# A change to a kernel

A Trainium2 kernel in Tile for eight cores. Each change is traced through the code before it is run; then its result is given, and at the end why.

## The inputs

From the reference program:

~~~python
kernel_name = 'mk_adaln_d1_jaxref_r8_d1f5a4'
~~~

The reference program's inputs, by name, type and shape, before any split over the cores:

~~~text
L0_attn_x: bfloat16 [2, 1024, 256]
L0_attn_Wq: bfloat16 [256, 2048]
L0_attn_bq: bfloat16 [2048]
L0_attn_Wk: bfloat16 [256, 512]
L0_attn_bk: bfloat16 [512]
L0_attn_Wv: bfloat16 [256, 512]
L0_attn_bv: bfloat16 [512]
L0_attn_Wo: bfloat16 [2048, 256]
L0_attn_bo: bfloat16 [256]
L0_ffn_w_gate: bfloat16 [256, 8]
L0_ffn_w1: bfloat16 [8, 256, 512]
L0_ffn_w3: bfloat16 [8, 256, 512]
L0_ffn_w2: bfloat16 [8, 512, 256]
L0_c: bfloat16 [2, 256]
L0_wmod: bfloat16 [256, 1536]
~~~

## The kernel

This version passes the check below.

~~~python
import numpy as np
import ml_dtypes
import concourse.bass as bass
from concourse import mybir
BF = mybir.dt.bfloat16
F32 = mybir.dt.float32
AF = mybir.ActivationFunctionType
ALU = mybir.AluOpType
AX = mybir.AxisListType.X
NH, NKV, HD, E, T, HALO = 16, 4, 128, 256, 256, 64
TL = T + HALO
NEXP = 8
NEG = -1e30
ORDER = """
5 6 7 8 9 10 11 12 13 14 15 16 17 18 19 20 21 22 23 24 25 26 0 27 28 1 29 30 31 32 2 84 33 34 35 77 36 86 37 38 39 85
40 88 41 42 43 90 44 87 89 45 91 78 46 92 47 81 93 48 49 94 50 51 3 52 83 53 54 4 55 97 82 96 56 98 57 95 58 59 101
102 100 99 60 104 61 62 103b 63 64 65 66 67 68 69 70 80 71 72 196 79 113 197b 73 74 75 114 76 105 199b 148 106 225
118b 149b 107 138 226b 227 109 117b 139 153 167 152 228b 140 115 108 141b 168 142 121 110 116 170 111 143 169 229 112b
122b 177 171 230 175 120 119b 178b 204 172b 176 125 231 182b 181 205 146 180 126 263 147 209b 179 198 264 206 127 200
128 173 151b 123 265 174b 130 144 201 129 233 145b 202 267 150b 183 131 207b 266 124b 132 184 268 203 210 154 188 211b
234 208 186 235 187 155 133 185 269 134 157 270 212 158 189 232 159 135 190 213 156 271 136 276 160 272 161 214 191
217 277 273 215 236 137 192 216 274b 162 279 238 278 289 163 280 218 281 193 237b 164 219 194 290 302 165b 294 220 291
282 221 292 166 283 303 293 222 295 195 307 223b 296 306 284 304 224 285 305 308 297 343 309 239 286 298 275 240 310
287 241 299 311 242 300 312 243 244 288 313 301 245 246 247 314 248 249b 250 315 346 251 316 347 348 259 252 317 352
253 260 349 254 353 354 255 358 318 256 319 257 320 359 355 360 350 258 321 261 323 361 364 325 262 339 351 366 365
340 356 367 370 357 371 372 341 362 342 373 344 376 377 363 378 368 379 382 369 383 345 384 374 385 387 375 388 389
322 380 324b 386 390 326 397 381 327 328 398 392 399 329 335 403 393 330 400 404 405 331 391 394 332 406 409 401 333
395 411 334 336 410 396 337 415 338 412 416 417 402 407 418 421 408 422 423 413 424 427 414 428 429 419 430 433 420
425 435 434 426 431 436 438 432 439 440 437 450 442 441 443 451 444 446 452 445 447 448 449 453 454 455 456
"""
PARTS = (1, 2)
PIECES = ((0, slice(0, 128), 0), (1, slice(0, 64), 1), (1, slice(64, 128), 2))
NACC = 6
QT = ("mm", "yp")
GT = {"ga": "pt", "gb": "yp"}
GBREL = 35000
NWARM = 72
def input_shard_spec():
    return {
        "L0_attn_x": ("core_a", None, None),
        "L0_c": ("core_a", None),
    }
def _tables():
    bf = ml_dtypes.bfloat16
    m = np.arange(64)
    freq = 1.0 / 10000.0 ** (2.0 * m / HD)
    t = np.arange(TL)
    ang = freq[:, None] * t[None, :]
    cos = np.repeat(np.cos(ang), 2, axis=0)
    sin = np.repeat(np.sin(ang), 2, axis=0)
    sc = 1.0 / np.sqrt(HD)
    ident = np.eye(128)
    J = np.zeros((128, 128))
    for i in range(64):
        J[2 * i, 2 * i + 1] = -1.0
        J[2 * i + 1, 2 * i] = 1.0
    tab = np.concatenate([ident, J.T, cos, sin, cos[:, HALO:] * sc, sin[:, HALO:] * sc], 1)
    r = np.arange(128)[:, None] % 32
    c = np.arange(96)[None, :]
    ok = (c >= r) & (c <= r + 64)
    mk = [np.where(ok & (c >= lo), 0.0, NEG) for lo in (0, 32, 64)]
    base = np.concatenate([mk[0]] * 4, 1)
    first = np.concatenate([mk[2], mk[1], mk[0], mk[0]], 1)
    variants = np.stack([first, base, base, base], 0)
    return tab.astype(bf), base.astype(bf), variants.astype(bf)
class _Sched:
    def __init__(self, caps):
        self.caps, self.tasks, self.writers, self.users, self.tag = caps, [], {}, {}, {}
        self.sec = ""
    def add(self, opts, r=(), w=(), tag=None, nalloc=1, rel=0.0, bias=0.0):
        deps = set()
        for n in r:
            deps.update(self.writers[n])
        i = len(self.tasks)
        alloc = []
        for n in w:
            if tag is not None and n in w[:nalloc]:
                self.tag[n] = tag
                alloc.append(n)
            self.writers.setdefault(n, []).append(i)
        for n in (*r, *w):
            if n in self.tag:
                self.users.setdefault(n, set()).add(i)
        nm = "".join(c for c in str(w[0]) if c.isalnum())
        self.tasks.append(dict(name=nm, rd=[n for n in r if n in self.tag], opts=opts, deps=deps, alloc=alloc, rel=rel, w=w, bias=bias, sec=self.sec))
        return i
    def order(self, text):
        for w in text.split():
            k = "abc".find(w[-1])
            yield self.tasks[int(w if k < 0 else w[:-1])]["opts"][max(k, 0)][2]
def _pe(cols, k=1):
    return k * max(30.0, cols * 0.5128)
def _dve(n, rate=1.0, ptr=0):
    return 66.0 + n / 0.96 / rate + 60.0 * ptr
def _act(n, ptr=0, sb=False, acc=0):
    return (93.0 if sb else 51.0) + n * 0.8333 + 93.0 * ptr + 93.0 * acc
def _pool(n):
    return 140.0 + 1.89 * n
def kernel(tc, ins, outs):
    nc = tc.nc
    tab_np, mask_np, mvar_np = _tables()
    tab_d = nc.inline_tensor(tab_np, name="k_tab")
    mask_d = nc.inline_tensor(mask_np, name="k_mask")
    mvar_d = nc.inline_tensor(mvar_np, name="k_mvar")
    x = ins["L0_attn_x"]
    out = outs[0]
    with tc.tile_pool(name="w", bufs=1) as wp, \
            tc.tile_pool(name="act", bufs=1) as ap, \
            tc.tile_pool(name="rot", bufs=3) as rp, \
            tc.tile_pool(name="ps", bufs=1, space=bass.MemoryType.PSUM) as pp:
        pid = nc.sync.partition_id()
        pos = pid % 4
        own = pos * T
        hal = (pos * T + (1024 - HALO)) % 1024
        cst = wp.tile([128, 256], BF, name="cst")
        rk = wp.tile([128, 2 * TL], BF, name="rk")
        rq = wp.tile([128, 2 * T], BF, name="rq")
        xs = ap.tile([128, 2, E], BF, name="xs")
        xh = ap.tile([64, E], BF, name="xh")
        b1 = wp.tile([20, 128], BF, name="b1")
        b2 = wp.tile([4, 128], BF, name="b2")
        cr = wp.tile([2, 128], BF, name="cr")
        wmod = wp.tile([128, 2, 6 * E], BF, name="wmod")
        wk = wp.tile([128, 2, 512], BF, name="wk")
        wv = wp.tile([128, 2, 512], BF, name="wv")
        wq = wp.tile([128, 2, 2048], BF, name="wq")
        wo = wp.tile([128, NH, E], BF, name="wo")
        wg = wp.tile([128, 2, NEXP], BF, name="wg")
        w1 = wp.tile([128, NEXP, 2, 512], BF, name="w1")
        w3 = wp.tile([128, NEXP, 2, 512], BF, name="w3")
        w2 = wp.tile([128, NEXP, 4, E], BF, name="w2")
        bo = wp.tile([128, E], BF, name="bo")
        msk0 = wp.tile([128, 384], BF, name="msk0")
        msk1 = wp.tile([128, 384], BF, name="msk1")
        wmod_v = ins["L0_wmod"][:, :].rearrange("(k p) n -> p k n", p=128)
        wq_v = ins["L0_attn_Wq"][:, :].rearrange("(k p) n -> p k n", p=128)
        nc.scalar.dma_start(out=cr[:], in_=ins["L0_c"][0, :].rearrange("(k p) -> k p", k=2))
        nc.scalar.dma_start(out=cst[:], in_=tab_d[:, 0:256])
        nc.scalar.dma_start(out=b1[16:20, :], in_=ins["L0_attn_bk"][:].rearrange("(k p) -> k p", p=128))
        nc.scalar.dma_start(out=b2[:], in_=ins["L0_attn_bv"][:].rearrange("(k p) -> k p", p=128))
        nc.sync.dma_start(out=xs[:], in_=x[0, bass.ds(own, T), :].rearrange("(t p) e -> p t e", p=128))
        nc.sync.dma_start(out=xh[:], in_=x[0, bass.ds(hal, HALO), :])
        nc.gpsimd.dma_start(out=b1[0:16, :], in_=ins["L0_attn_bq"][:].rearrange("(k p) -> k p", p=128))
        nc.sync.dma_start(out=wmod[:, :, 0:512], in_=wmod_v[:, :, 0:512])
        nc.sync.dma_start(out=wk[:], in_=ins["L0_attn_Wk"][:, :].rearrange("(k p) n -> p k n", p=128))
        nc.sync.dma_start(out=rk[:], in_=tab_d[:, 256:256 + 2 * TL])
        nc.sync.dma_start(out=wq[:, :, 0:1024], in_=wq_v[:, :, 0:1024])
        nc.sync.dma_start(out=rq[:], in_=tab_d[:, 256 + 2 * TL:])
        nc.sync.dma_start(out=msk0[:], in_=mvar_d[bass.ds(pos, 1), :, :].rearrange("o p n -> (o p) n"))
        nc.sync.dma_start(out=wv[:], in_=ins["L0_attn_Wv"][:, :].rearrange("(k p) n -> p k n", p=128))
        nc.sync.dma_start(out=wq[:, :, 1024:], in_=wq_v[:, :, 1024:])
        nc.sync.dma_start(out=wmod[:, :, 512:1536], in_=wmod_v[:, :, 512:1536])
        nc.sync.dma_start(out=msk1[:], in_=mask_d[:])
        nc.sync.dma_start(out=wo[:], in_=ins["L0_attn_Wo"][:, :].rearrange("(h p) n -> p h n", p=128))
        nc.sync.dma_start(out=bo[:], in_=ins["L0_attn_bo"][:].rearrange("(o p) -> o p", o=1).broadcast_to([128, E]))
        nc.sync.dma_start(out=wg[:], in_=ins["L0_ffn_w_gate"][:, :].rearrange("(k p) n -> p k n", p=128))
        w1v = ins["L0_ffn_w1"][:, :, :].rearrange("e (k p) n -> p e k n", p=128)
        w3v = ins["L0_ffn_w3"][:, :, :].rearrange("e (k p) n -> p e k n", p=128)
        w2v = ins["L0_ffn_w2"][:, :, :].rearrange("e (k p) n -> p e k n", p=128)
        for e in range(NEXP):
            nc.sync.dma_start(out=w1[:, e, :, :], in_=w1v[:, e, :, :])
            nc.sync.dma_start(out=w3[:, e, :, :], in_=w3v[:, e, :, :])
            nc.sync.dma_start(out=w2[:, e, :, :], in_=w2v[:, e, :, :])
        o = 0
        ident = cst[:, 0:128]
        Jt = cst[:, 128:256]
        cosk = rk[:, 0:TL]
        sink = rk[:, TL:2 * TL]
        cosq = rq[:, 0:T]
        sinq = rq[:, T:2 * T]
        wz = wp.tile([128, 128], BF, name="wz")
        nc.vector.memset(wz[:], 0.0)
        ones = wp.tile([1, 128], BF, name="ones")
        nc.vector.memset(ones[:], 1.0)
        eps = wp.tile([128, 4], F32, name="eps")
        nc.vector.memset(eps[:], -0.5)
        S = _Sched({"mm": 2, "sp": 2, "pt": 1, "op": 2, "yp": 1})
        V = {}
        def psum(key, tag, dt=F32):
            V[key] = pp.tile([128, 512 if dt == F32 else 1024], dt, name="p" + tag, tag=tag, bufs=S.caps[tag])
            return V[key]
        D, A_, P_, G_ = "DVE", "ACT", "PE", "POOL"
        vec, act, pe, gps = nc.vector, nc.scalar, nc.tensor, nc.gpsimd
        bc = wp.tile([128, 24], F32, name="bc")
        th = wp.tile([128, 2], F32, name="th")
        sc2 = wp.tile([128, 2], F32, name="sc2")
        scb = wp.tile([128, 2], BF, name="scb")
        scB = wp.tile([128, 2, 128], BF, name="scB")
        modc = wp.tile([128, 8], F32, name="modc")
        xn = ap.tile([128, 3, E], BF, name="xn")
        hT = [ap.tile([128, TL], BF, name=f"hT{k}") for k in range(2)]
        cc2 = wp.tile([128, 2], F32, name="cc2")
        def f_tc():
            pe.transpose(psum("tc", "mm", BF)[:, 0:2], cr[:, :], ident[0:2, 0:2])
        S.add([(P_, 60, f_tc)], w=["tc"], tag="mm", rel=3150, bias=3000)
        S.add([(D, 70, lambda: vec.tensor_copy(cc2[:], V["tc"][:, 0:2]))], r=["tc"], w=["cc2"])
        S.add([(A_, 95, lambda: act.activation(th[:], cc2[:], AF.Tanh, scale=0.5))], r=["cc2"], w=["th"], rel=3750)
        def f_tb():
            tb = psum("tb", "mm", BF)
            pe.transpose(tb[:, 0:20], b1[:, :], ident[0:20, 0:20])
            pe.transpose(tb[:, 20:24], b2[:, :], ident[0:4, 0:4])
        S.add([(P_, 60, f_tb)], w=["tb"], tag="mm", rel=5900)
        S.add([(D, 92, lambda: vec.tensor_copy(bc[:], V["tb"][:, 0:24]))], r=["tb"], w=["bc"])
        def f_warm(i):
            if i == 0:
                psum("warm", "yp")
            pe.matmul(V["warm"][:, 0:128], lhsT=wz[:], rhs=wz[:], start=True, stop=True)
        for i in range(NWARM):
            S.add([(P_, _pe(128), lambda i=i: f_warm(i))], r=[("wm", i - 1)] if i else [], w=["warm", ("wm", i)], tag="yp", rel=800 + 107 * min(i, 42), bias=-5000 * (i > 0))
        S.add([(D, 70, lambda: vec.scalar_tensor_tensor(sc2[:], th[:], 1.0, cc2[:], op0=ALU.add, op1=ALU.mult))],
              r=["th", "cc2"], w=["sc2"])
        S.add([(D, 70, lambda: vec.tensor_scalar(scb[:], sc2[:], 0.5, None, op0=ALU.mult))], r=["sc2"], w=["scb"])
        for k in range(2):
            S.add([(D, 163, lambda k=k: vec.tensor_scalar(scB[:, k, :], ident, 0.0, scb[:, k:k + 1], op0=ALU.mult, op1=ALU.add))],
                  r=["scb"], w=["scB"], bias=-3000, rel=7800)
        def mod_cols(nm, base, dst, rel):
            def f():
                mp = psum(nm, "pt")
                for j in range(4):
                    for k in range(2):
                        pe.matmul(mp[:, j:j + 1], lhsT=wmod[:, k, base + j * 128:base + (j + 1) * 128],
                                  rhs=scb[:, k:k + 1], start=(k == 0), stop=(k == 1))
            S.add([(P_, 230, f)], r=["scb"], w=[nm], tag="pt", rel=rel)
            S.add([(D, 70, lambda: vec.tensor_copy(modc[:, dst:dst + 2], V[nm][:, 0:2]))], r=[nm], w=[nm + "c"])
            S.add([(D, 70, lambda: vec.tensor_scalar(modc[:, dst + 2:dst + 4], V[nm][:, 2:4], 1.0, None, op0=ALU.add))],
                  r=[nm], w=[nm + "c"])
        mod_cols("moda", 0, 0, 5250)
        def ln(src, dst, nm, r, w, rel=0.0):
            p = src.shape[0]
            st = ap.tile([128, 6], F32, name=nm + "st")
            mv = ap.tile([128, 2], F32, name=nm + "mv")
            rs = ap.tile([128, 2], F32, name=nm + "rs")
            S.add([(D, 335, lambda: vec.bn_stats(st[:p, :], src))], r=r, w=[nm + "st"], rel=rel)
            S.add([(D, 75, lambda: vec.bn_aggr(mv[:p, :], st[:p, :]))], r=[nm + "st"], w=[nm + "mv"])
            S.add([(D, 70, lambda: vec.tensor_scalar(rs[:p, 0:1], mv[:p, 1:2], 1e-5, None, op0=ALU.add))], r=[nm + "mv"], w=[nm + "ve"])
            S.add([(G_, 505, lambda: gps.tensor_tensor(rs[:p, 1:2], rs[:p, 0:1], eps[:p, 0:1], op=ALU.pow))], r=[nm + "ve"], w=[nm + "rs"])
            S.add([(D, 256, lambda: vec.tensor_scalar(dst, src, mv[:p, 0:1], rs[:p, 1:2], op0=ALU.subtract, op1=ALU.mult))],
                  r=[nm + "rs", nm + "mv"], w=[w])
        st1 = ap.tile([128, 3, 6], F32, name="st1")
        mv1 = ap.tile([128, 3, 2], F32, name="mv1")
        rs1 = ap.tile([128, 2, 3], F32, name="rs1")
        nc.vector.memset(mv1[:], 1.0)
        tiles = ((xs[:, 0, :], 128), (xs[:, 1, :], 128), (xh[:, :], 64))
        for i, (src, p) in enumerate(tiles):
            S.add([(D, 335, lambda i=i, src=src, p=p: vec.bn_stats(st1[:p, i, :], src))], w=[("st1", i)], rel=4460 if i == 2 else 3830)
            S.add([(D, 75, lambda i=i, p=p: vec.bn_aggr(mv1[:p, i, :], st1[:p, i, :]))], r=[("st1", i)], w=[("mv1", i)])
        MV = [("mv1", i) for i in range(3)]
        for a, b in ((0, 1), (1, 3)):
            S.add([(D, 70, lambda a=a, b=b: vec.tensor_scalar(rs1[:, 0, a:b], mv1[:, a:b, 1], 1e-5, None, op0=ALU.add))], r=MV[a:b], w=[("ve1", a)])
            S.add([(G_, 510, lambda a=a, b=b: gps.tensor_tensor(rs1[:, 1, a:b], rs1[:, 0, a:b], eps[:, a:b], op=ALU.pow))], r=[("ve1", a)], w=[("rs1", a)])
        for i, (src, p) in enumerate(tiles):
            S.add([(D, 256, lambda i=i, src=src, p=p: vec.tensor_scalar(xn[:p, i, :], src, mv1[:p, i, 0:1], rs1[:p, 1, i:i + 1],
                                                                       op0=ALU.subtract, op1=ALU.mult))], r=[("rs1", min(i, 1)), MV[i]], w=[f"xn{i}"])
        for i, p, c0 in ((0, 128, 64), (1, 128, 192), (2, 64, 0)):
            for k in range(2):
                def f(i=i, p=p, c0=c0, k=k):
                    if ("tp", k) not in V:
                        psum(("tp", k), "mm", BF)
                    pe.transpose(V["tp", k][:, c0:c0 + p], xn[0:p, i, k * 128:(k + 1) * 128], ident[0:p, 0:p])
                S.add([(P_, 107, f)], r=[f"xn{i}"], w=[("tp", k)], tag="mm")
        for k in range(2):
            S.add([(A_, _act(TL, 2), lambda k=k: act.activation(hT[k][:], V["tp", k][:, 0:TL], AF.Identity,
                                                                 scale=modc[:, 2 + k:3 + k], bias=modc[:, k:k + 1])),
                   (D, _dve(TL, 1, 2), lambda k=k: vec.tensor_scalar(hT[k][:], V["tp", k][:, 0:TL], modc[:, 2 + k:3 + k],
                                                                     modc[:, k:k + 1], op0=ALU.mult, op1=ALU.add))],
                  r=[("tp", k), "modac"], w=[f"hT{k}"])
        HT = ["hT0", "hT1"]
        kb = ap.tile([128, NKV, TL], BF, name="kb")
        kr = [ap.tile([128, TL], BF, name=f"kr{g}") for g in range(NKV)]
        kj = [ap.tile([128, TL], BF, name=f"kj{g}") for g in range(NKV)]
        tmp = [[ap.tile([128, TL], BF, name=f"kt{g}{j}") for j in range(2)] for g in range(NKV)]
        def kproj(g):
            def f():
                kp = psum(("kp", g), "mm")
                for k in range(2):
                    pe.matmul(kp[:, 0:TL], lhsT=wk[:, k, g * 128:(g + 1) * 128], rhs=hT[k][:], start=(k == 0), stop=(k == 1))
            S.add([(P_, _pe(TL, 2), f)], r=HT, w=[("kp", g)], tag="mm", rel=6100)
            S.add([(A_, _act(TL, 1), lambda: act.activation(kb[:, g, :], V["kp", g][:, 0:TL], AF.Identity, bias=bc[:, 16 + g:17 + g])),
                   (D, _dve(TL, 1, 1), lambda: vec.tensor_scalar(kb[:, g, :], V["kp", g][:, 0:TL], bc[:, 16 + g:17 + g], None, op0=ALU.add))],
                  r=[("kp", g), "bc"], w=[("kb", g)])
            def fj():
                jp = psum(("jp", g), "mm")
                pe.matmul(jp[:, 0:TL], lhsT=Jt, rhs=kb[:, g, :], start=True, stop=True)
            S.add([(P_, _pe(TL), fj)], r=[("kb", g)], w=[("jp", g)], tag="mm")
            S.add([(e, c, lambda e=en: e.tensor_tensor(tmp[g][0][:], kb[:, g, :], cosk, op=ALU.mult))
                   for e, c, en in ((D, _dve(TL, 2), vec), (G_, _pool(TL), gps))], r=[("kb", g)], w=[("kt", g, 0)], rel=6600)
            S.add([(D, _dve(TL), lambda: vec.tensor_tensor(tmp[g][1][:], V["jp", g][:, 0:TL], sink, op=ALU.mult))],
                  r=[("jp", g)], w=[("kt", g, 1)], rel=6600)
            S.add([(e, c, lambda e=en: e.tensor_tensor(kr[g][:], tmp[g][0][:], tmp[g][1][:], op=ALU.add))
                   for e, c, en in ((D, _dve(TL, 2), vec), (G_, _pool(TL), gps))], r=[("kt", g, 0), ("kt", g, 1)], w=[("kr", g)])
            def fj2():
                jr = psum(("jr", g), "mm")
                pe.matmul(jr[:, 0:TL], lhsT=Jt, rhs=kr[g][:], start=True, stop=True)
            S.add([(P_, _pe(TL), fj2)], r=[("kr", g)], w=[("jr", g)], tag="mm")
            S.add([(A_, _act(TL), lambda: act.activation(kj[g][:], V["jr", g][:, 0:TL], AF.Copy, scale=-1.0)),
                   (D, _dve(TL), lambda: vec.tensor_scalar(kj[g][:], V["jr", g][:, 0:TL], -1.0, None, op0=ALU.mult))], r=[("jr", g)], w=[("kj", g)])
        vs = [ap.tile([128, 512], BF, name=f"vs{b}") for b in range(4)]
        def vproj(b):
            def f():
                vp = psum(("vp", b), "op")
                for k in range(2):
                    pe.matmul(vp[:], lhsT=hT[k][:, 64 * b:64 * b + 128], rhs=wv[:, k, :], start=(k == 0), stop=(k == 1))
            S.add([(P_, _pe(512, 2), f)], r=HT, w=[("vp", b)], tag="op", rel=9750)
            S.add([(D, _dve(512), lambda: vec.tensor_copy(vs[b][:], V["vp", b][:])),
                   (A_, _act(512), lambda: act.activation(vs[b][:], V["vp", b][:], AF.Copy))], r=[("vp", b)], w=[("vs", b)])
        qb = [ap.tile([128, 4, T], BF, name=f"qb{g}") for g in range(NKV)]
        QA = [ap.tile([128, 8, 4, 32], BF, name=f"QA{g}") for g in range(NKV)]
        QB = [ap.tile([128, 8, 4, 32], BF, name=f"QB{g}") for g in range(NKV)]
        def qproj(g):
            for hp in range(2):
                def f(hp=hp):
                    qp = psum(("qp", g, hp), QT[hp])
                    for j in range(2):
                        h = g * 4 + hp * 2 + j
                        for k in range(2):
                            pe.matmul(qp[:, j * T:(j + 1) * T], lhsT=wq[:, k, h * 128:(h + 1) * 128],
                                      rhs=hT[k][:, HALO:], start=(k == 0), stop=(k == 1))
                S.add([(P_, _pe(T, 4), f)], r=HT, w=[("qp", g, hp)], tag=QT[hp], rel=8150 if g < 2 else 11400)
                def ev(eng, hp=hp):
                    for j in range(2):
                        h = g * 4 + hp * 2 + j
                        o_, i_ = qb[g][:, hp * 2 + j, :], V["qp", g, hp][:, j * T:(j + 1) * T]
                        if eng == A_:
                            act.activation(o_, i_, AF.Identity, bias=bc[:, h:h + 1])
                        else:
                            vec.tensor_scalar(o_, i_, bc[:, h:h + 1], None, op0=ALU.add)
                S.add([(A_, 2 * _act(T, 1), lambda ev=ev: ev(A_)), (D, 2 * _dve(T, 1, 1), lambda ev=ev: ev(D))],
                      r=[("qp", g, hp), "bc"], w=[("qb", g, hp), ("qb", g)])
            for hp in range(2):
                for dst, tabl, nm in ((QA, cosq, "QA"), (QB, sinq, "QB")):
                    def fm(eng, dst=dst, tabl=tabl, hs=slice(hp * 2, hp * 2 + 2)):
                        eng.tensor_tensor(dst[g][:, :, hs, :].rearrange("p b h q -> p h b q"), qb[g][:, hs, :].rearrange("p h (b q) -> p h b q", b=8),
                                          tabl.rearrange("p (b q) -> p b q", b=8).unsqueeze(1).broadcast_to([128, 2, 8, 32]), op=ALU.mult)
                    S.add([(D, _dve(512, 2), lambda fm=fm: fm(vec)), (G_, _pool(512), lambda fm=fm: fm(gps))], r=[("qb", g, hp)], w=[(nm, g, hp), (nm, g)], rel=8600)
        OT = [[ap.tile([128, 4, 128], BF, name=f"OT{bp}{g}") for g in range(NKV)] for bp in range(2)]
        ypt = {}
        Pnt = [[ap.tile([128, 2, 320], BF, name=f"Pn{bp}{g}") for g in range(NKV)] for bp in range(2)]
        for bp in range(2):
            for g in range(NKV):
                nc.vector.memset(Pnt[bp][g][:].rearrange("p a (b x) -> p a b x", b=2)[:, :, :, 96:160], 0.0)
        def attn(bp, g):
            key = (bp, g)
            msk = msk0 if bp == 0 else msk1
            P = ap.tile([128, 4, 96], BF, name=f"P{bp}{g}")
            Pn = Pnt[bp][g]
            PT = ap.tile([128, 4, 128], BF, name=f"PT{bp}{g}")
            nm = ap.tile([128, 4], F32, name=f"nm{bp}{g}")
            ls = ap.tile([128, 4], F32, name=f"ls{bp}{g}")
            rl = ap.tile([128, 4], F32, name=f"rl{bp}{g}")
            def fs():
                sp = psum(("sp", key), "sp")
                pe.matmul(sp[:, 0:384], lhsT=ident, rhs=msk[:], start=True, stop=False, skip_group_check=True)
                for i in range(4):
                    b = 4 * bp + i
                    for q_, k_, last in ((QA, kr, False), (QB, kj, True)):
                        pe.matmul(sp[:, i * 96:(i + 1) * 96], lhsT=q_[g][:, b, :, :], rhs=k_[g][:, 32 * b:32 * b + 96],
                                  start=False, stop=last, skip_group_check=True)
            S.add([(P_, _pe(384) + _pe(96, 8), fs)], r=[("QA", g), ("QB", g), ("kr", g), ("kj", g)], w=[("sp", key)], tag="sp")
            S.add([(D, _dve(384), lambda: vec.tensor_reduce(nm[:], V["sp", key][:, 0:384].rearrange("p (i k) -> p i k", i=4), axis=AX, op=ALU.max, negate=True))],
                  r=[("sp", key)], w=[("nm", key)])
            for i in range(4):
                S.add([(A_, _act(96, 1, acc=1), lambda i=i: act.activation(P[:, i, :], V["sp", key][:, i * 96:(i + 1) * 96], AF.Exp,
                                                                           bias=nm[:, i:i + 1], accum_out=ls[:, i:i + 1]))],
                      r=[("sp", key), ("nm", key)], w=[("P", key)])
            S.add([(D, 94, lambda: vec.reciprocal(rl[:], ls[:]))], r=[("P", key)], w=[("rl", key)])
            S.add([(G_, 800, lambda: gps.tensor_tensor(Pn[:].rearrange("p a (b x) -> p a b x", b=2)[:, :, :, 0:96], P[:].rearrange("p (a b) k -> p a b k", a=2),
                                                       rl[:].rearrange("p (a b) -> p a b", a=2).unsqueeze(3).broadcast_to([128, 2, 2, 96]), op=ALU.mult))],
                  r=[("rl", key), ("P", key)], w=[("Pn", key)])
            def ft():
                pt = psum(("pt", key), "pt", BF)
                for i in range(4):
                    pe.transpose(pt[:, i * 128:(i + 1) * 128], Pn[:, i // 2, (i % 2) * 128:(i % 2) * 128 + 128], ident)
            S.add([(P_, _pe(128, 4), ft)], r=[("Pn", key)], w=[("pt", key)], tag="pt")
            S.add([(D, 331, lambda: vec.tensor_copy(PT[:].rearrange("p i k -> p (i k)"), V["pt", key][:, 0:512])),
                   (A_, _act(512), lambda: act.activation(PT[:].rearrange("p i k -> p (i k)"), V["pt", key][:, 0:512], AF.Copy))], r=[("pt", key)], w=[("PT", key)])
            def fo():
                o_ = psum(("op", key), "op")
                for bb in range(2):
                    pe.matmul(o_[:, bb * 256:(bb + 1) * 256], lhsT=vs[2 * bp + bb][:, g * 128:(g + 1) * 128],
                              rhs=PT[:, 2 * bb:2 * bb + 2, :].rearrange("p i k -> p (i k)"), start=True, stop=True)
            S.add([(P_, _pe(256, 2), fo)], r=[("PT", key), ("vs", 2 * bp), ("vs", 2 * bp + 1)], w=[("op", key)], tag="op")
            oo = OT[bp][g][:].rearrange("p h (b q) -> p b h q", b=4)
            oi = lambda: V["op", key][:].rearrange("p (b h q) -> p b h q", b=4, h=4)
            S.add([(A_, _act(512, 1), lambda: act.activation(oo, oi(), AF.Identity, bias=bc[:, 20 + g:21 + g])),
                   (D, _dve(512, 1, 1), lambda: vec.tensor_scalar(oo, oi(), bc[:, 20 + g:21 + g], None, op0=ALU.add))],
                  r=[("op", key), "bc"], w=[("OT", key)])
            def fw():
                if g == 0:
                    psum(("yp", bp), "yp")
                yp = V["yp", bp]
                for h in range(4):
                    pe.matmul(yp[:, 0:E], lhsT=OT[bp][g][:, h, :], rhs=wo[:, g * 4 + h, :], start=(g == 0 and h == 0), stop=(g == 3 and h == 3))
            S.add([(P_, _pe(256, 4), fw)], r=[("OT", key)] + ([("w", bp, g - 1)] if g else []), w=[("yp", bp), ("w", bp, g)], tag="yp")
        gate = {}
        def mod_gate(base, nm, rel):
            s2 = wp.tile([128, E], F32, name=nm + "s")
            m2 = wp.tile([128, E], F32, name=nm + "m")
            g_ = gate[nm] = wp.tile([128, E], F32, name=nm)
            def f():
                mp = psum(nm + "p", GT[nm])
                for k in range(2):
                    pe.matmul(mp[:, 0:E], lhsT=scB[:, k, :], rhs=wmod[:, k, base:base + E], start=(k == 0), stop=(k == 1))
            S.add([(P_, _pe(256, 2), f)], r=["scB"], w=[nm + "p"], tag=GT[nm], rel=rel)
            S.add([(A_, _act(E), lambda: act.activation(m2[:], V[nm + "p"][:, 0:E], AF.Abs, scale=2.0))], r=[nm + "p"], w=[nm + "m"])
            S.add([(D, _dve(E), lambda: vec.tensor_scalar(s2[:], V[nm + "p"][:, 0:E], 0.0, 0.5, op0=ALU.is_ge, op1=ALU.subtract))], r=[nm + "p"], w=[nm + "s"])
            S.add([(D, _dve(E), lambda: vec.scalar_tensor_tensor(g_[:], m2[:], 0.5, s2[:], op0=ALU.max, op1=ALU.mult))], r=[nm + "m", nm + "s"], w=[nm])
        x1 = [ap.tile([128, E], F32, name=f"x1{t}") for t in range(2)]
        x1n = [ap.tile([128, E], BF, name=f"x1n{t}") for t in range(2)]
        h2T = [ap.tile([128, 2, 128], BF, name=f"h2T{t}") for t in range(2)]
        wts = [ap.tile([128, NEXP], F32, name=f"wts{t}") for t in range(2)]
        tie = wp.tile([128, NEXP], F32, name="tie")
        for e in range(NEXP):
            nc.gpsimd.memset(tie[:, e:e + 1], -1.2e-7 * e)
        xr = [ap.tile([128, E], F32, name=f"xr{t}") for t in range(2)]
        gbo = ap.tile([128, E], F32, name="gbo")
        def resid():
            S.add([(G_, 680, lambda: gps.tensor_tensor(gbo[:], bo[:], gate["ga"][:], op=ALU.mult))], r=["ga"], w=["gbo"], rel=16500)
            for t in range(2):
                S.add([(G_, 680, lambda t=t: gps.tensor_tensor(xr[t][:], xs[:, t, :], gbo[:], op=ALU.add)),
                       (D, _dve(E), lambda t=t: vec.tensor_tensor(xr[t][:], xs[:, t, :], gbo[:], op=ALU.add))], r=["gbo"], w=[("xr", t)])
        def outp(t):
            yt = ap.tile([128, E], F32, name=f"yt{t}")
            S.add([(D, _dve(E), lambda: vec.tensor_tensor(yt[:], V["yp", t][:, 0:E], gate["ga"][:], op=ALU.mult))], r=[("yp", t), "ga"], w=[("yt", t)])
            S.add([(D, _dve(E), lambda: vec.tensor_tensor(x1[t][:], yt[:], xr[t][:], op=ALU.add))], r=[("yt", t), ("xr", t)], w=[("x1", t)])
            ln(x1[t][:], x1n[t][:], f"l2{t}", [("x1", t)], ("x1n", t))
            for k in range(2):
                def f(k=k):
                    pe.transpose(psum(("tq", t, k), "mm", BF)[:, 0:128], x1n[t][:, k * 128:(k + 1) * 128], ident)
                S.add([(P_, 66, f)], r=[("x1n", t)], w=[("tq", t, k)], tag="mm")
            for k in range(2):
                o_ = (h2T[t][:, k, :], lambda k=k: V["tq", t, k][:, 0:128])
                S.add([(A_, _act(128, 2), lambda k=k, o_=o_: act.activation(o_[0], o_[1](), AF.Identity, scale=modc[:, 6 + k:7 + k], bias=modc[:, 4 + k:5 + k])),
                       (D, _dve(128, 1, 2), lambda k=k, o_=o_: vec.tensor_scalar(o_[0], o_[1](), modc[:, 6 + k:7 + k], modc[:, 4 + k:5 + k], op0=ALU.mult, op1=ALU.add))],
                      r=[("tq", t, k), "modbc"], w=[("h2T", t)])
            def fl():
                lp = psum(("lp", t), "mm")
                for k in range(2):
                    pe.matmul(lp[:, 0:NEXP], lhsT=h2T[t][:, k, :], rhs=wg[:, k, :], start=(k == 0), stop=(k == 1))
            S.add([(P_, 60, fl)], r=[("h2T", t)], w=[("lp", t)], tag="mm")
            lt = ap.tile([128, NEXP], F32, name=f"lt{t}")
            ltb = ap.tile([128, NEXP], F32, name=f"ltb{t}")
            m8 = ap.tile([128, 8], F32, name=f"m8{t}")
            nb = ap.tile([128, 1], F32, name=f"nb{t}")
            th_ = ap.tile([128, NEXP], F32, name=f"th_{t}")
            nu = ap.tile([128, NEXP], F32, name=f"nu{t}")
            ex = ap.tile([128, NEXP], F32, name=f"ex{t}")
            es = ap.tile([128, 1], F32, name=f"es{t}")
            re = ap.tile([128, 1], F32, name=f"re{t}")
            wu = ap.tile([128, NEXP], F32, name=f"wu{t}")
            n = lambda a: (a, t)
            S.add([(A_, 65, lambda: act.activation(lt[:], V["lp", t][:, 0:NEXP], AF.Tanh, scale=1.0 / 30.0))], r=[("lp", t)], w=[n("lt")])
            S.add([(D, 74, lambda: vec.tensor_reduce(nb[:], lt[:], axis=AX, op=ALU.max, negate=True))], r=[n("lt")], w=[n("nb")])
            S.add([(D, 74, lambda: vec.tensor_scalar(nb[:], nb[:], 15.0, None, op0=ALU.mult))], r=[n("nb")], w=[n("nb2")])
            S.add([(A_, 190, lambda: act.activation(th_[:], lt[:], AF.Tanh, scale=15.0, bias=nb[:]))], r=[n("lt"), n("nb2")], w=[n("th_")])
            S.add([(D, 74, lambda: vec.tensor_scalar(nu[:], th_[:], -1.0, 1.0, op0=ALU.mult, op1=ALU.add))], r=[n("th_")], w=[n("nu")])
            S.add([(D, 74, lambda: vec.reciprocal(nu[:], nu[:]))], r=[n("nu")], w=[n("nu2")])
            S.add([(D, 100, lambda: vec.scalar_tensor_tensor(ex[:], th_[:], 1.0, nu[:], op0=ALU.add, op1=ALU.mult, accum_out=es[:]))],
                  r=[n("th_"), n("nu2")], w=[n("ex")])
            S.add([(D, 74, lambda: vec.reciprocal(re[:], es[:]))], r=[n("ex")], w=[n("re")])
            S.add([(D, 74, lambda: vec.tensor_tensor(ltb[:], lt[:], tie[:], op=ALU.add))], r=[n("lt")], w=[n("ltb")])
            S.add([(D, 74, lambda: vec.max(m8[:], ltb[:]))], r=[n("ltb")], w=[n("m8")])
            S.add([(D, 130, lambda: vec.scalar_tensor_tensor(wu[:], ltb[:], m8[:, 1:2], ex[:], op0=ALU.is_ge, op1=ALU.mult))],
                  r=[n("ltb"), n("m8"), n("ex")], w=[n("wu")])
            S.add([(D, 130, lambda: vec.tensor_scalar(wts[t][:], wu[:], re[:], None, op0=ALU.mult))], r=[n("wu"), n("re")], w=[n("wts")])
        mine = [ap.tile([128, E], BF, name=f"mine{t}") for t in range(2)]
        allx = [("P", (bp, g)) for bp in range(2) for g in range(NKV)]
        warm = wp.tile([128, 1], BF, name="warm")
        w2g = wp.tile([128, NEXP - NACC, 4, E], BF, name="w2g")
        def w2gate(e):
            S.add([(G_, 2100, lambda: gps.tensor_tensor(w2g[:, e - NACC, :, :], w2[:, e, :, :], gate["gb"][:].unsqueeze(1).broadcast_to([128, 4, E]), op=ALU.mult))],
                  r=["gb"], w=[("w2g", e)], rel=36500, bias=20000)
        def silu_table():
            S.add([(A_, 1283 + 95, lambda: act.activation(warm[:], wz[:, 0:1], AF.Silu))], r=allx, w=["silu"])
        def expert(t, e):
            i = t * NEXP + e
            if e == 0:
                V["acc", t] = ap.tile([128, E], F32, name=f"acc{t}")
            acc = V["acc", t]
            key = (t, e)
            tg = ("mm", "sp", "op")[i % 3]
            ty = "pt" if i < 4 or i % 2 == 0 else "yp"
            last = i == 2 * NEXP - 1
            nsub = 2 if last else 1
            w = 512 // nsub
            sg = rp.tile([128, 512], BF, name=f"sg{t}{e}", tag="sg", bufs=4)
            hh = rp.tile([128, 512], BF, name=f"hh{t}{e}", tag="hh", bufs=4)
            prev = [("ytok", i - 3)] if i >= 3 else []
            prev += [("gtok", i - 1)] if i else []
            for u in range(nsub):
                cols = slice(u * w, u * w + w)
                for w_, nm in ((w1, "gp"), (w3, "up")):
                    def f(w_=w_, nm=nm, u=u):
                        if u == 0:
                            psum((nm, key), tg)
                        for c in range(u * 4 // nsub, (u + 1) * 4 // nsub):
                            for k in range(2):
                                pe.matmul(V[nm, key][:, c * 128:(c + 1) * 128], lhsT=w_[:, e, k, c * 128:(c + 1) * 128],
                                          rhs=h2T[t][:, k, :], start=(k == 0), stop=(k == 1))
                    S.add([(P_, _pe(128, 8 // nsub), f)], r=[("h2T", t)] + prev, w=[(nm, key), (nm, key, u)] + ([("gtok", i)] if nm == "up" and u == nsub - 1 else [("gsub", nm, i, u)]), tag=tg)
                    prev = [("gsub", nm, i, u)]
                S.add([(A_, _act(w), lambda cols=cols: act.activation(sg[:, cols], V["gp", key][:, cols], AF.Silu))], r=[("gp", key, u), "silu"], w=[("sg", key, u)])
                S.add([(D, _dve(w), lambda cols=cols: vec.tensor_tensor(hh[:, cols], sg[:, cols], V["up", key][:, cols], op=ALU.mult))],
                      r=[("sg", key, u), ("up", key, u)], w=[("hh", key, u)])
                S.users.setdefault(("gp", key), set()).add(len(S.tasks) - 2)
                S.users.setdefault(("up", key), set()).add(len(S.tasks) - 1)
            parts = PARTS[t] if e == NEXP - 1 else 1
            prev = [("ytok", i - 1)] if i else []
            for u in range(nsub):
                for h in range(parts):
                    def fy(h=h, u=u):
                        tg_ = ty if h == 0 else "pt"
                        if u == 0:
                            V["y", key, h] = pp.tile([128, 512], F32, name="p" + tg_, tag=tg_, bufs=S.caps[tg_])
                        y = V["y", key, h]
                        p0, p1 = h * 128 // parts, (h + 1) * 128 // parts
                        for c in range(u * 4 // nsub, (u + 1) * 4 // nsub):
                            pe.matmul(y[p0:p1, 0:E], lhsT=hh[:, c * 128 + p0:c * 128 + p1], rhs=w2g[:, e - NACC, c, :] if e >= NACC else w2[:, e, c, :], start=(c == 0), stop=(c == 3))
                    end = u == nsub - 1 and h == parts - 1
                    S.add([(P_, _pe(256, 4 // nsub), fy)], r=[("hh", key, u)] + ([("w2g", e)] if e >= NACC else []) + prev,
                          w=[("y", key, h), ("ytok", i) if end else ("ysub", i, u, h)], tag=ty if h == 0 else "pt")
                    prev = [("ysub", i, u, h)]
            if e == 0:
                S.add([(D, _dve(E, 1, 1), lambda: vec.tensor_scalar(acc[:], V["y", key, 0][:, 0:E], wts[t][:, e:e + 1], None, op0=ALU.mult))],
                      r=[("y", key, 0), ("wts", t)], w=[("acc", t, e)])
            elif e < NACC:
                S.add([(D, _dve(E, 1, 1), lambda: vec.scalar_tensor_tensor(acc[:], V["y", key, 0][:, 0:E], wts[t][:, e:e + 1], acc[:], op0=ALU.mult, op1=ALU.add))],
                      r=[("y", key, 0), ("wts", t), ("acc", t, e - 1)], w=[("acc", t, e)])
        every = [ap.tile([128, 8, E], BF, name=f"every{t}") for t in range(2)]
        def final(t):
            f = ap.tile([128, E], F32, name=f"f{t}")
            z = ap.tile([128, E], F32, name=f"z{t}")
            S.add([(D, _dve(E), lambda: vec.tensor_tensor(f[:], V["acc", t][:], gate["gb"][:], op=ALU.mult))], r=[("acc", t, NACC - 1), "gb"], w=[("f", t)])
            S.add([(D, _dve(E), lambda: vec.tensor_tensor(z[:], f[:], x1[t][:], op=ALU.add))], r=[("f", t), ("x1", t)], w=[("z", t, NACC - 1)])
            for e in range(NACC, NEXP):
                parts = PARTS[t] if e == NEXP - 1 else 1
                for h in range(parts):
                    rows = slice(h * 128 // parts, (h + 1) * 128 // parts)
                    dst, nm = (mine[t], ("mine", t, h)) if e == NEXP - 1 else (z, ("z", t, e))
                    S.add([(D, _dve(E, 1, 1), lambda e=e, h=h, rows=rows, dst=dst: vec.scalar_tensor_tensor(dst[rows, :], V["y", (t, e), h][rows, 0:E], wts[t][rows, e:e + 1], z[rows, :],
                                                                                                           op0=ALU.mult, op1=ALU.add))],
                          r=[("y", (t, e), h), ("wts", t), ("z", t, e - 1)], w=[nm])
            for h in range(PARTS[t]):
                rows = slice(h * 128 // PARTS[t], (h + 1) * 128 // PARTS[t])
                k = t + h
                S.add([(G_, 335, lambda rows=rows, k=k: cc.remote_dma_broadcast_einops(every[t][rows], mine[t][rows, :], remote_sem=cc.sems[k], repeat="R p f -> S p R f"))],
                      r=[("mine", t, h)] + ([("sent", k - 1)] if k else []), w=[("sent", k)])
        def sec(name, fn, *a):
            S.sec = name
            fn(*a)
        for g in range(NKV):
            sec(f"k{g}", kproj, g)
            sec(f"q{g}", qproj, g)
            if g == 0:
                sec("v0", vproj, 0)
                sec("v0", vproj, 1)
            sec(f"a0{g}", attn, 0, g)
        sec("v1", vproj, 2)
        sec("v1", vproj, 3)
        sec("ga", mod_gate, 2 * E, "ga", 12950)
        sec("mb", mod_cols, "modb", 3 * E, 4, 12950)
        sec("ga", resid)
        sec("o0", outp, 0)
        for g in range(NKV):
            sec(f"a1{g}", attn, 1, g)
        sec("o1", outp, 1)
        sec("gb", mod_gate, 5 * E, "gb", GBREL)
        sec("f", silu_table)
        for e in range(NACC, NEXP):
            sec("f", w2gate, e)
        for t in range(2):
            for e in range(NEXP):
                sec("f", expert, t, e)
            sec("z", final, t)
        EN = mybir.EngineType
        seq = S.order(ORDER)
        with tc.collective(replica_groups=[list(range(8))], shared_outs=[every[0][:], every[1][:]], sems=3) as cc:
            with tc.manual_schedule(engines={EN.PE, EN.DVE, EN.Activation, EN.Pool}):
                for fn in seq:
                    fn()
            for t, rows, k in PIECES:
                cc.wait_inc(cc.sems[k], 16, acquire=[every[t][rows]])
        for t, rows, k in PIECES:
            (nc.scalar if k == 2 else nc.sync).dma_start(out=out[:, :, :].rearrange("b s e -> (b s) e").rearrange("(r t p) e -> t p r e", t=2, p=128)[t][rows],
                                                         in_=every[t][rows])
~~~

## The check

Each version is built for the chip and then run in the instruction-level simulator with its race detector on. The run must end, and the outputs must be finite and agree with the reference within bounds. A version can fail by a data race, a semaphore race, a deadlock, NaN or inf, wrong values, a read of memory that it has not written, or a refusal by the build. The simulator fills memory that was never written with NaN and refuses most reads of bytes that still belong to an earlier tile. Tile gives a tile its slot at its first write; tiles of one tag take their slots in the order in which the code first writes them, while other ready work may be reordered; a deadlock over slots is found when the kernel is built.

## Change 1, to the kernel above

~~~diff
--- before.py
+++ after.py
@@ -12,21 +12,21 @@
 NEXP = 8
 NEG = -1e30
 ORDER = """
-5 6 7 8 9 10 11 12 13 14 15 16 17 18 19 20 21 22 23 24 25 26 0 27 28 1 29 30 31 32 2 84 33 34 35 77 36 86 37 38 39 85
-40 88 41 42 43 90 44 87 89 45 91 78 46 92 47 81 93 48 49 94 50 51 3 52 83 53 54 4 55 97 82 96 56 98 57 95 58 59 101
-102 100 99 60 104 61 62 103b 63 64 65 66 67 68 69 70 80 71 72 196 79 113 197b 73 74 75 114 76 105 199b 148 106 225
-118b 149b 107 138 226b 227 109 117b 139 153 167 152 228b 140 115 108 141b 168 142 121 110 116 170 111 143 169 229 112b
-122b 177 171 230 175 120 119b 178b 204 172b 176 125 231 182b 181 205 146 180 126 263 147 209b 179 198 264 206 127 200
-128 173 151b 123 265 174b 130 144 201 129 233 145b 202 267 150b 183 131 207b 266 124b 132 184 268 203 210 154 188 211b
-234 208 186 235 187 155 133 185 269 134 157 270 212 158 189 232 159 135 190 213 156 271 136 276 160 272 161 214 191
-217 277 273 215 236 137 192 216 274b 162 279 238 278 289 163 280 218 281 193 237b 164 219 194 290 302 165b 294 220 291
-282 221 292 166 283 303 293 222 295 195 307 223b 296 306 284 304 224 285 305 308 297 343 309 239 286 298 275 240 310
-287 241 299 311 242 300 312 243 244 288 313 301 245 246 247 314 248 249b 250 315 346 251 316 347 348 259 252 317 352
-253 260 349 254 353 354 255 358 318 256 319 257 320 359 355 360 350 258 321 261 323 361 364 325 262 339 351 366 365
-340 356 367 370 357 371 372 341 362 342 373 344 376 377 363 378 368 379 382 369 383 345 384 374 385 387 375 388 389
-322 380 324b 386 390 326 397 381 327 328 398 392 399 329 335 403 393 330 400 404 405 331 391 394 332 406 409 401 333
-395 411 334 336 410 396 337 415 338 412 416 417 402 407 418 421 408 422 423 413 424 427 414 428 429 419 430 433 420
-425 435 434 426 431 436 438 432 439 440 437 450 442 441 443 451 444 446 452 445 447 448 449 453 454 455 456
+5 6 7 8 9 10 11 12 13 14 15 16 17 18 19 20 21 22 23 24 25 26 0 27 28 1 29 30 31 32 2 84 33 34 35 77 36 86 37 38 39 78
+40 85 41 87 88 42 43 44 90 45 46 89 81 91 92 47 48 49 83 50 82 51 93 52 3 94 53 54 55 56 4 57 58 97 96 98 59 60 95 61
+62 63 102 101 100 99 64 104 65 66 103b 67 68 69 70 71 72 73 74 79 75 76 137 80 105 138 147 106 140 145 148 108 107 121
+146b 151b 115 122b 152 113 150 116 149b 109 223 114 110 193 120 175 119b 224b 194b 165 118 176 173 196 117 225 166 179
+203 180b 174 227 167 168 123 204 169 178b 111 177 139 112 221 141 124b 125 208b 207 222b 142 195 143 126 226 259 170b
+144 197 129 229 228 130 201 230 127 198 232 171 260 128 202b 172 153 131 263 261 231 234b 199 264 205b 132 154 262 200
+133 181 155 265 206 156 134 158 182 157 233 135b 266 183 209 185 159 267 186 136 210 184 160 187 212 271 161 213 214
+268 272 188 211 162 269 189 215 283 163b 276 190 274 216 284 275 164 191b 273 287 277 295 217 288 285 218 286 296 192
+219 289 278 298 220 279 297 300 280 235 290 299 281 236 270 301 291 335 237 282 238 302 239 292 240 303 293 304 241
+305 243 242 294 245b 244 306 246 338 307 247 339 248 255 308 340 256 344 249 309 250 341 331 346 345 251 333 342 252
+310 332 347 350 253 334 351 257 352 336 254 311 356 258 343 357 353 358 348 359 362 312 349 363 364 337 313 354 365
+314 315 368 316 355 369 317 370 360 371 374 375 361 376 366 377 379 367 318 380 319 381 327 320 372 328 321 322 382
+389 323 390 373 391 324 378 384 325 385 395 326 329 383 386 397 330 396 392 401 387 398 393 388 403 402 394 407 404
+399 409 405 400 408 406 413 410 414 415 411 416 419 412 420 421 425 422 417 427 426 418 423 428 430 424 431 432 429
+442 434 433 435 443 436 438 444 437 439 440 441 445 446 447 448
 """
 PARTS = (1, 2)
 PIECES = ((0, slice(0, 128), 0), (1, slice(0, 64), 1), (1, slice(64, 128), 2))
@@ -346,7 +346,6 @@
             PT = ap.tile([128, 4, 128], BF, name=f"PT{bp}{g}")
             nm = ap.tile([128, 4], F32, name=f"nm{bp}{g}")
             ls = ap.tile([128, 4], F32, name=f"ls{bp}{g}")
-            rl = ap.tile([128, 4], F32, name=f"rl{bp}{g}")
             def fs():
                 sp = psum(("sp", key), "sp")
                 pe.matmul(sp[:, 0:384], lhsT=ident, rhs=msk[:], start=True, stop=False, skip_group_check=True)
@@ -362,10 +361,9 @@
                 S.add([(A_, _act(96, 1, acc=1), lambda i=i: act.activation(P[:, i, :], V["sp", key][:, i * 96:(i + 1) * 96], AF.Exp,
                                                                            bias=nm[:, i:i + 1], accum_out=ls[:, i:i + 1]))],
                       r=[("sp", key), ("nm", key)], w=[("P", key)])
-            S.add([(D, 94, lambda: vec.reciprocal(rl[:], ls[:]))], r=[("P", key)], w=[("rl", key)])
             S.add([(G_, 800, lambda: gps.tensor_tensor(Pn[:].rearrange("p a (b x) -> p a b x", b=2)[:, :, :, 0:96], P[:].rearrange("p (a b) k -> p a b k", a=2),
-                                                       rl[:].rearrange("p (a b) -> p a b", a=2).unsqueeze(3).broadcast_to([128, 2, 2, 96]), op=ALU.mult))],
-                  r=[("rl", key), ("P", key)], w=[("Pn", key)])
+                                                       ls[:].rearrange("p (a b) -> p a b", a=2).unsqueeze(3).broadcast_to([128, 2, 2, 96]), op=ALU.divide))],
+                  r=[("P", key)], w=[("Pn", key)])
             def ft():
                 pt = psum(("pt", key), "pt", BF)
                 for i in range(4):
~~~

### Trace

1. Hunks in order.
   - `ORDER` is replaced. It fixes the instruction order of PE, DVE, Activation and Pool in the scheduled region, the engine choice (suffix `b`) and the order in which the PSUM tags `mm`, `sp`, `pt`, `op`, `yp` are taken.
   - The tile `rl{bp}{g}` ([128,4] F32) is dropped, eight times.
   - The DVE task `vec.reciprocal(rl[:], ls[:])` is dropped. The Pool multiply becomes a divide by `ls`, still with `broadcast_to([128, 2, 2, 96])`, and its `r=` loses `("rl", key)`.

2. Do the indices in the new text match the renumbered tasks? `attn` had 13 `S.add` calls (score, max, 4 exp, reciprocal, Pn, ft, PT, fo, OT, fw) and now has 12. Eight calls give 457 − 8 = 449 tasks, 0 to 448, and the new text ends at 448. Landmarks:
   - 0–4 are tc/cc2/th/tb/bc, 5–76 warm, 77–83 sc2/scb/scB/moda, 84–104 LN and hT.
   - Group g=0: k 105–112, q 113–120, v 121–124, attn 125–136. g=1: k 137, q 145, attn 153. g=2: 165, 173, 181. g=3: 193, 201, 209.
   - v1 221–224, ga 225–228, mb 229–231, resid 232–234, outp0 235–258.
   - attn(1,·) starts at 259, 271, 283, 295; outp1 is 307–330, gb 331–334, silu 335, w2gate 336–337.
   - t=0 experts 338–383, final 384–388; t=1 experts 389–441, final 442–448.
   
   The last expert has 8 tasks in its two up/gate halves (430–437) and 4 in `fy` (438–441). This agrees with 448.

3. Does every `b` name a task with a second option? 103b is hT0 on DVE, 146b/202b are q evacuations, 151b/149b/119b/180b/178b/208b/205b are QA/QB on Pool, 122b/124b/222b/224b are vs on ACT, 194b is kb on DVE, 170b is kr on Pool, 234b is xr1 on DVE, 135b/163b/191b are OT on DVE, 245b is h2T on DVE. Each list has two tuples. No Pool option touches PSUM: QA/QB read `qb`, and kr reads `tmp`. Closed.

4. First stretch: does any task precede its producer? 0, 1 (cc2), 2 (th), 77, 78 (scb), then 81 (moda). 84/85 precede 90, then 91; 87 and 89 precede 92, then 93. 94 follows 91; 96 and 95 follow 93. Transposes 97, 98, 102, 101, 100, 99 follow their xn, and `if ("tp", k) not in V` lets 97 and 98 make the two `mm` tiles. 104 follows 98, 100, 102 and 83/82; 103b follows 97, 101, 99. 4 (bc) precedes 138. Closed.

5. `mm` has two slots, so it is enough that for each new tile the tile two earlier has all its readers already placed. The sequence is 0, 3, 97, 98, 137, 105, 145, 107, 113, 193, 165, 173, 167, 111, 139, 195, 143, 201, 171, 199, 243, 242, 246, 338, 339, 356, 357, 314, 315, 374, 375, 318, 395, 396, 413, 414, 430, 431.
   - 145 takes 137's slot after 138; 107 takes 105's after 106; 113 after 146; 193 after 109; 165 after 114; 173 after 194.
   - 167 after 166; 111 after 174; 139 after 169; 195 after 112; 143 after 141; 201 after 197; 171 after 144; 199 after 202.
   - 246 after 245; 338 after 244; 339 after 247; 314 after 358; 315 after 359; 318 (after 374's reader 376); 395 after 377; 396 after 319.
   
   All placed first, so no slot cycle here.

6. `sp`, two slots: 125, 259, 153, 181, 209, 271, 283, 295, 344, 345, 362, 363, 379, 380, 401, 402, 419, 420. 153 comes after 126 and 127–130 (128 is the last). 181 comes after 260–264 (262 last). 209 follows 157, 271 follows 184, 283 follows 211, 295 follows 273. 344 follows 284–288, and 345 follows 299. Closed.

7. One-slot tags.
   - `yp`: warm, 147 (read by 148), 115 (116), 175 (176), 203 (204), 136…220 read by 235, 270…306 read by 307, 331 read by 333/332, 372 read by 373, 383 read by 387, 399, 411, 423, 438. Between 136 and 235 no other `yp` write appears, nor between 270 and 307, so each accumulation keeps its bank.
   - `pt`: 81, 225 (227, 226), 229 (230, 231), 132 (133), 266 (267), 160 (161), 188 (189), 216 (217), 278 (279), 290 (291), 302 (303), 342 (343), 348 (349), 354, 360, 366, 378 (386), 393 (394), 405, 417, 429 (444), 439. Each reader stands before the next writer.

8. `op`: 121, 223, 123 (after 122), 221 (after 224), 134 (after 124), 268 (after 222), 162 (after 135), 190 (after 269), 218 (after 163), 280 (after 191), 292 (after 219), 304 (after 281), 350 (after 293), 351 (after 305), then 368/369, 389/390, 407/408, 425/426, each after sg/hh of the tile two back. Closed.

9. Operands of attention. 125 needs 117–120, 110, 112: all earlier. 153 needs 149–152, 142, 144. 181 needs 177–180, 170, 172. 209 needs 205–208, 198, 200; 206 stands on the same line, before 209. 134 needs vs0/vs1 (122, 124); 268 needs 222, 224. The fw chains 136, 164, 192, 220 and 270, 282, 294, 306 are ascending.

10. Tail and rotating tiles. hh first writes run 341, 347, 353, 359, 365, …, and with `bufs=4` the fifth, 365, needs 342 placed: it is. 371 needs 348, 377 needs 354, 382 needs 360, 392 needs 366, 433 needs 411: all placed. Silu 335 comes after 299, the last Exp, and before 340. 336 and 337 precede 378 and 383. 258 precedes 343, 330 precedes 394. `mine` 387 precedes 388, and 445, 446 precede 447, 448, with 388 earlier still. The sender order on Pool is unchanged.

11. The divide itself. Who writes `ls` before it is read? The four exps write `accum_out=ls[:, i:i + 1]`. In the text 129, 130, 127, 128 precede 131; 155–158 precede 159; 183–186 precede 187; 211–214 precede 215; 261–264 precede 265; 276, 274, 275, 273 precede 277; 285–288 precede 289; 297–300 precede 301. Could Pool read `ls` before ACT has written it, now that DVE no longer stands between? `ls` is a Tile tile and its ACT-to-Pool dependency comes from tile accesses, not from the scheduler's name `("rl", key)`. The wait that went with the reciprocal is replaced by one on the accumulators.

12. Could the divisor be zero or unfinished? `negate=True` max feeds `bias=nm`, so the largest exponent is 0, its exp is about 1, and `ls` is at least about 1. P/ls equals P·(1/ls) up to rounding, and the bf16 output `Pn` dominates. Values stay finite.

13. Is a Pool divide with a stride-0 fp32 `in1` and bf16 `in0` legal? Both operands and the output are in SBUF, and shapes and dtypes equal those of the former multiply by `rl`. Only the op code differs. The Trainium skill says the ordinary elementwise path of this engine computes in fp32, but does not list `divide`. The printed Pool code already uses `ALU.pow`, which does not prove divide; a refusal remains possible. The gap columns 96:160 are still zeroed by the memset on `Pnt`, outside the written range.

14. Weighing. Every dependency and slot release points backward in the one new order, so no cycle, no missing `V` key and no early read is found. SBUF use shrinks by the `rl` tiles. The riskiest new access is Pool's read of `ls`, closed by the four `accum_out` exps placed before each Pn. The residual doubt is builder support for divide on Pool. The forecast is that the version passes.

Verdict before the run: it passes the check (chance of passing: 88 in 100).

### Result

The version was refused by the build.

~~~text
AssertionError: tensor_tensor on nc.gpsimd: divide with in0 dt.bfloat16, in1 dt.float32 and out dt.bfloat16 has no Pool-engine datapath: with a floating-point out the Pool engine runs only pow, or add, subtract and mult on floating-point inputs (neuron-cc: NCC_IBIR766 "the Pool engine only supports pow/add/subtract/mult for float TensorTensor", or NCC_IXCG966 / NCC_IXCG083 when in0 is a 32- or 64-bit integer); use nc.vector.tensor_tensor
~~~

## Trying a fix

The build refuses a `tensor_tensor` on `nc.gpsimd`: `divide` with bfloat16 `in0`, float32 `in1` and bfloat16 out. Those operands are `P`, `ls` and `Pn` in the 800 ns Pool task of `attn`, where the change put `op=ALU.divide` in place of the multiply by `rl`. Step 13 left the refusal open without deciding it. With a floating-point output, Pool's `tensor_tensor` runs only pow, or add, subtract and mult on floating-point inputs, as the message puts it. The repair must form P/ls from those: raise `ls` to -1 on Pool, then multiply, inside the one task, so the 449 numbers of `ORDER` stay. The exponent needs a tile of -1.0, since `eps` holds -0.5. A `reciprocal` on the vector engine, as before the change, would also do, but would bring the inverse back onto DVE. The other printed Pool `tensor_tensor` calls use only pow, mult and add.

~~~diff
--- before.py
+++ after.py
@@ -175,4 +175,6 @@
         eps = wp.tile([128, 4], F32, name="eps")
         nc.vector.memset(eps[:], -0.5)
+        mone = wp.tile([128, 4], F32, name="mone")
+        nc.vector.memset(mone[:], -1.0)
         S = _Sched({"mm": 2, "sp": 2, "pt": 1, "op": 2, "yp": 1})
         V = {}
@@ -362,7 +364,9 @@
                                                                            bias=nm[:, i:i + 1], accum_out=ls[:, i:i + 1]))],
                       r=[("sp", key), ("nm", key)], w=[("P", key)])
-            S.add([(G_, 800, lambda: gps.tensor_tensor(Pn[:].rearrange("p a (b x) -> p a b x", b=2)[:, :, :, 0:96], P[:].rearrange("p (a b) k -> p a b k", a=2),
-                                                       ls[:].rearrange("p (a b) -> p a b", a=2).unsqueeze(3).broadcast_to([128, 2, 2, 96]), op=ALU.divide))],
-                  r=[("P", key)], w=[("Pn", key)])
+            def fnorm():
+                gps.tensor_tensor(ls[:], ls[:], mone[:], op=ALU.pow)
+                gps.tensor_tensor(Pn[:].rearrange("p a (b x) -> p a b x", b=2)[:, :, :, 0:96], P[:].rearrange("p (a b) k -> p a b k", a=2),
+                                  ls[:].rearrange("p (a b) -> p a b", a=2).unsqueeze(3).broadcast_to([128, 2, 2, 96]), op=ALU.mult)
+            S.add([(G_, 800, fnorm)], r=[("P", key)], w=[("Pn", key)])
             def ft():
                 pt = psum(("pt", key), "pt", BF)
~~~

Both Pool instructions now use an op that the message lists, in dtypes the passing kernel already gave Pool. Tile orders the pow after the four `accum_out` writes and the multiply after the pow; both split the partitions alike. `ls` is at least about 1, so its inverse is finite. One 128 by 4 tile comes while eight `rl` tiles are gone. What remains is a fault in the new `ORDER` that the refusal hid, though the trace's slot and dependency checks found none. Chance of passing: 90 in 100.

The patched version passed the check.

The run confirms that a Pool `pow` followed by `mult` builds and agrees with the reference under the new `ORDER`; the patched version was not run on a chip. The patch cures the fault and adds no unneeded order. It gives up the single divide for two Pool instructions and one -1.0 tile, overwrites `ls`, and still keeps reciprocal and multiply off DVE. No other printed place needs mending.

## Why change 1 failed

The deciding rule comes from the message: with a floating-point output, Pool's `tensor_tensor` has only a short list of ops, and `divide` is not on it. Operand shapes and memory play no part. Before the change, DVE's `reciprocal` formed the inverse in `rl` and Pool only multiplied by it, over the same shapes and dtypes, so no division reached Pool. The task offers only `G_`, so no choice of engine in `ORDER` could avoid the refusal.

On a chip. The build refuses this version, so no program exists and nothing reaches a chip.

The trace in hindsight. Step 13 reached the right place, said "Only the op code differs", and noted that `ALU.pow` "does not prove divide; a refusal remains possible". Step 14 then forecast a pass, at 88 in 100. It named builder support for divide on Pool as the residual doubt, but it treated an unlisted op as probably legal.

The printed code gave a hint, not a proof: in the original, every Pool `tensor_tensor` uses `mult`, `add` or `pow`, and the softmax division was split into a DVE `reciprocal` and a Pool multiply. The message supplies the full rule. Someone who knew it could have decided the case from `op=ALU.divide` with `BF` and `F32` operands.

The failing version never reached the simulator. The patched version did, with the same `ORDER`, and passed, so the check found no slot deadlock, early read or race there. That agrees with the conclusion of steps 2 to 10, and with steps 11 and 12 as far as the `ls` writes and a finite inverse go. The divide itself was never run.

To carry over. When a change moves or swaps the op of a `tensor_tensor` on Pool, check that op against what Pool runs for a floating-point out (pow, or add, subtract and mult on floating-point inputs). A divide with a floating-point out cannot run as a `tensor_tensor` on Pool; it can be split into an inverse and a multiply, as before the change with DVE's `reciprocal`; the patched version forms the inverse on Pool too, with `pow` and an exponent of -1.0.
